# A change to a kernel

A Trainium2 kernel in raw Bass. Each change is traced through the code before it is run; then its result is given, and at the end why.

## The inputs

The reference program's inputs, by name, type and shape:

~~~text
x: float32 [16, 64, 64, 96]
L0_conv_W1: float32 [384, 96]
L0_conv_b1: float32 [384]
L0_conv_W2: float32 [96, 384]
L0_conv_b2: float32 [96]
L0_conv_coef: float32 [384, 3]
L1_conv_W_in: float32 [384, 96]
L1_conv_conv_w: float32 [192, 3]
L1_conv_conv_b: float32 [192]
L1_conv_W_x: float32 [38, 192]
L1_conv_W_dt: float32 [192, 6]
L1_conv_b_dt: float32 [192]
L1_conv_A_log: float32 [192, 16]
L1_conv_D: float32 [192]
L1_conv_W_out: float32 [96, 192]
~~~

## The kernel

This version passes the check below. Parts that the changes do not touch are left out, as marked.

~~~python
from contextlib import ExitStack
import numpy as np
import concourse.bass as bass
from concourse import mybir
F32 = mybir.dt.float32
BF16 = mybir.dt.bfloat16
ALU = mybir.AluOpType
ACT = mybir.ActivationFunctionType
NS, HH, WW, C = 16, 64, 64, 96
L = HH * WW
GROUP = 3
HID = 384
NF = HID // 128
GW, GH = 100, 98
NB = GW // 4
BC = 4 * GH
DI, DSTATE, RANK = 192, 16, 6
T = 512
NC8 = L // T
NJ, NQ = DI // 32, DSTATE // 4
NU = NJ * NQ
NG = NU // 3
NHC, NAV, NHS = 6, 8, 6
XB_H = 8
LEAD = 2
RING = 3
BATCH = 8
OUT_AT = 20
AT = {
    "pe": dict(pb=1, red=5),
    "act": dict(xn=8, y=(18, 6), d=13, mid=23, batch=16),
    "dve": dict(),
    "pool": dict(u=23, bc=(17, 20), y=(18, 9)),
    "sp": dict(rd=(1, 2, 3, 4), ru=(7, 9, 11, 13), cs=(15, 16, 17, 18), dl=20, du=3, x1=19, out=23),
}
LAG = {"pe": 0, "act": 4, "dve": 2, "pool": 1, "sp": 1}
UNRINGED = ("SLD", "WLD", "DLD", "WARM")
BATCHED = ("X", "Z", "DBC", "DT")
def s_steps():
    out = []
    for b in range(HH // XB_H):
        out += [("ST", b), ("SA", b), ("SB", b)]
    return out
def w_steps():
    out = []
    for b in range(NB + 3):
        if b < NB:
            out.append(("W_up", b))
        if 1 <= b <= NB:
            out += [("W_f", b - 1, f) for f in range(NF)]
        if b >= 3 and (b % 2 == 0 or b == NB + 2):
            out.append(("W_dn", (b - 3) // 2))
        if 2 <= b <= NB + 1:
            out.append(("W_2", b - 2))
    return out
def d_steps():
    return [(h, k) for k in range(NC8) for h in ("D_lo", "D_hi")]
W_HEAD = 72
S_LAST, W_FIRST, W_LAST, D_FIRST, D_LAST = 86, 106, 91, 101, 136
X_AT, Z_AT, DBC_AT, DT_AT = (10, 7), (11, 11), 15, 18
KEEP_FREE = tuple(range(9, 11))
PE_US = {"ST": 0.45, "SA": 0.70, "SB": 0.70, "W_up": 0.70, "W_f": 0.71, "W_2": 2.10, "W_dn": 0.75, "D_lo": 1.20, "D_hi": 1.20,
         "X": 2.72, "Z": 0.92, "DBC": 1.82, "DT": 0.50, "OUT": 2.70, "WARM": 0.215}
PE_PB, PE_RED = 0.22, 1.00
WARM_TO = 4.8
OFFSET = {"S": 2, "D": 1}
def even(steps, lo, hi):
    free = [p for p in range(lo, hi + 1) if p % NU not in KEEP_FREE]
    return [(free[i * len(free) // len(steps)], st) for i, st in enumerate(steps)]
def loads(lo, hi, rows):
    load = {}
    for p in range(lo, hi + 1):
        load[p] = PE_PB * (p % 3 == AT["pe"]["pb"]) + PE_RED * ((p - AT["pe"]["red"]) % 3 == 0)
    for p, st in rows:
        if lo <= p <= hi:
            load[p] += PE_US.get(st[0], 0.2)
    return load
def level(steps, lo, hi, rows):
    load = loads(lo, hi, rows)
    groups = {}
    for p in range(lo, hi + 1):
        groups.setdefault((p - 1) // 3, []).append(p)
    for limit in range(300, 1200, 5):
        out, todo = [], list(steps)
        for slots in groups.values():
            room = limit / 100 * len(slots) / 3 - sum(load[p] for p in slots)
            share = room / len(slots)
            for i, p in enumerate(slots):
                while (todo and p % NU not in KEEP_FREE and room >= PE_US[todo[0][0]] / 2
                       and room > share * (len(slots) - 1 - i)):
                    room -= PE_US[todo[0][0]]
                    out.append((p, todo.pop(0)))
        if not todo:
            return out
    raise ValueError("the steps find no place")
def warm(rows):
    load = loads(0, NC8 * NU - 1, rows)
    out = []
    for p in range(3, NC8 * NU, 3):
        short = WARM_TO - load[p] - load[p - 1] - load[p - 2]
        out += [(p, ("WARM", p, i)) for i in range(int(short / PE_US["WARM"]))]
    return out
def mamba_rows(k, z_only=False):
    at = k * NU
    rows = [(at + Z_AT[t], ("Z", k, t)) for t in range(2)]
    if not z_only:
        rows += [(at + X_AT[t], ("X", k, t)) for t in range(2)] + [(at + DBC_AT, ("DBC", k))]
        rows += [(at + DT_AT, ("DT", k, t)) for t in range(2)]
    return rows
def stage_rows(s, w_head, w_tail, d, beside=()):
    rows, w = [], w_steps()
    if s:
        rows += [(0, ("SLD", 0))] + even(s_steps(), 3, S_LAST) + [(S_LAST + 5, ("SG1", 0)), (S_LAST + 10, ("SG2", 0))]
    if d:
        rows += [(D_FIRST - 6, ("DLD", 0)), (D_FIRST - 2, ("DG", 0))] + even(d_steps(), D_FIRST, D_LAST)
        rows += [(D_LAST + 5, ("DG1", 0)), (D_LAST + 10, ("DG2", 0))]
    if w_tail:
        rows += level(w[W_HEAD:], 0, W_LAST, rows + list(beside))
    if w_head:
        rows += [(S_LAST + 4, ("WLD", 0)), (W_FIRST - 3, ("WG", 0))] + even(w[:2], W_FIRST - 8, W_FIRST - 6)
        rows += level(w[2:W_HEAD], W_FIRST, NC8 * NU - 1, rows + list(beside))
    return rows
def padded(rows):
    rows = sorted(rows, key=lambda r: r[0])
    n = sum(st[0] not in UNRINGED for _, st in rows)
    return rows + [(rows[-1][0], ("PAD", i)) for i in range(-n % RING)]
def plan_of(kind):
    rows = []
    for k in range(NC8):
        if kind != "last" or k < NC8 - LEAD:
            rows += mamba_rows(k)
        elif k == NC8 - LEAD:
            rows += mamba_rows(k, True)
        rows.append((k * NU + OUT_AT, ("PAD", -1) if kind == "first" and k == 0 else ("OUT", k)))
    if kind == "last":
        rows.append((NC8 * NU + OUT_AT, ("OUT", NC8)))
        return padded(rows)
    rows = stage_rows(kind != "tail", kind != "tail", True, True, rows) + rows
    return padded(rows + (warm(rows) if kind != "tail" else []))
def plan_before():
    rows = [r for r in stage_rows(False, True, False, False) if r[0] > 140]
    for k in (NC8 - 2, NC8 - 1):
        rows += [r for r in mamba_rows(k) if not (k == NC8 - 2 and r[1][0] == "Z")]
    return padded(rows)
def head_before():
    return [st for p, st in stage_rows(True, True, False, False) if 90 <= p <= 140]
def alone(*streams):
    rows = []
    for steps in streams:
        rows += [(i / len(steps), st) for i, st in enumerate(steps)]
    return padded(rows)
def build(nc, A):
    ctx = ExitStack()
    with ctx:
        def sb(name, shape, dt=F32):
            return ctx.enter_context(nc.sbuf_tensor(name, shape, dt))
        def ps(name, shape):
            return ctx.enter_context(nc.psum_tensor(name, shape, F32))
        def sem(name):
            return ctx.enter_context(nc.semaphore(name))
        t1_d = nc.dram_tensor("t1_scratch", [NS, GW, HH * C], F32, kind="Internal").ap()
        v2_d = nc.dram_tensor("v2_scratch", [NS, HH, GW, C], F32, kind="Internal").ap()
        xt_d = nc.dram_tensor("xt_scratch", [NS, C, L], F32, kind="Internal").ap()
        x1_d = nc.dram_tensor("x1_scratch", [NS, C, L], F32, kind="Internal").ap()
        dl_d = nc.dram_tensor("delta_scratch", [2, DI, T], F32, kind="Internal").ap()
        du_d = nc.dram_tensor("deltax_scratch", [2, DI, T], F32, kind="Internal").ap()
        dc_d = nc.dram_tensor("c_scratch", [2, DSTATE, T], F32, kind="Internal").ap()
# ... lines 168 to 170 left out
        dn_w = sb("dn_w", [GW, 96])
# ... lines 172 to 192 left out
        xb = sb("xb", [128, 2, 4, C])
# ... lines 194 to 199 left out
        rr = sb("rr", [GW, 2, 4, C])
# ... lines 201 to 214 left out
        gnd = sb("gnd", [C, 2])
# ... lines 216 to 246 left out
        py = ps("py", [128, 512])
        ld_w = sem("ld_w")
        sp_passed = sem("sp_passed")
        zset = sem("zset")
        setup_v = sem("setup_v")
        setup_a = sem("setup_a")
        pe_conv = sem("pe_conv")
        cb_free = [sem(f"cb_free{i}") for i in range(RING)]
        xb_ld = [sem("xb_ld0"), sem("xb_ld1")]
        t1_st = sem("t1_st")
        t1_ld = [sem("t1_ld0"), sem("t1_ld1")]
        v2_st = [sem("v2_st0"), sem("v2_st1")]
        rr_ld = [sem("rr_ld0"), sem("rr_ld1")]
        xs_bn = sem("xs_bn")
        x1_bn = sem("x1_bn")
        dve_m = [sem("dve_ms"), sem("dve_md")]
        act_dd = sem("act_dd")
        act_v = [sem("act_vs"), sem("act_vd")]
        xt_st = sem("xt_st")
        xt_ld = [sem("xt_ld0"), sem("xt_ld1")]
        x1_st = [sem("x1_st0"), sem("x1_st1")]
        act_w = sem("act_w")
        pool_w = sem("pool_w")
        pool_s = sem("pool_s")
        pool_d = sem("pool_d")
# ... lines 272 to 290 left out
        pool_hc = sem("pool_hc")
        pe_red = sem("pe_red")
        act_y = sem("act_y")
        act_d = sem("act_d")
        pool_y = sem("pool_y")
        pool_g = sem("pool_g")
        out_st = sem("out_st")
        xtok = A["x"].rearrange("s h w c -> s (h w) c")
        otok = A["out"].rearrange("s h w c -> s (h w) c")
        def tok(ap, s, t0_, n):
            v = ap[bass.ds(s, 1), t0_:t0_ + n, :].rearrange("o t c -> (o t) c")
            return v.rearrange("(i p) c -> p i c", p=128)
        loads = [
            (up_w[:, :, :], A["up_w"]), (up_h[:, :], A["up_h"]), (dn_h[:, :], A["dn_h"]),
            (dn_w[:, :], A["dn_w"]), (ident[:, :], A["ident"]), (gavg[:, :], A["gavg"]),
            (w1t[:, :], A["W1T"]), (w2t[:, :, :], A["W2T"].rearrange("(f p) c -> p f c", p=128)),
            (g2[:, 0, :, 0:C], A["W1"].rearrange("(f p) c -> p f c", p=128)),
            (b1t[:, :], A["b1"]),
            (coef[:, :, :], A["coef"].rearrange("(f p) k -> p f k", p=128)),
# ... lines 310 to 319 left out
            (wdt[32:32 + RANK, :], A["WdtT"]), (wdt[96:96 + RANK, :], A["WdtT"]),
            (wx[:, :, 0:RANK + 2 * DSTATE], A["WxT"].rearrange("(t p) e -> p t e", p=C)),
            (wx[:, :, 96:96 + RANK], A["WxT"][:, 2 * DSTATE:2 * DSTATE + RANK].rearrange("(t p) e -> p t e", p=C)),
        ]
        N_FREE = len(loads) - 2
        HEAD = w_steps()[:W_HEAD] + [("WLD", 0), ("WG", 0)]
        SETUP_STEPS = 3
        N_SETUP = 12
        BEFORE = [alone([("SLD", 0)] + s_steps() + [("SG1", 0), ("SG2", 0)]),
                  alone([("WLD", 0), ("WG", 0)] + w_steps(), [("SLD", 0)] + s_steps()),
                  alone([("DLD", 0), ("DG", 0)] + d_steps() + [("DG1", 0), ("DG2", 0)], head_before()), plan_before()]
        FIRST, FULL, TAIL, LAST = [plan_of(kind) for kind in ("first", "full", "tail", "last")]
        LOOPS = NS - 2
        def ringed(plan):
            return sum(st[0] not in UNRINGED for _, st in plan)
        UF = ringed(FULL)
        starts = [SETUP_STEPS]
        for plan in BEFORE:
            starts.append(starts[-1] + ringed(plan))
        base_full = starts[-1]
        base_tail = base_full + LOOPS * UF
        assert ringed(FIRST) == UF and UF % RING == 0 and all(v % RING == 0 for v in starts)
        class Steps:
            def __init__(self, plan, base, thirds, s, prev=None, whole_w=False):
                self.plan, self.base, self.thirds, self.s, self.prev = plan, base, thirds, s, prev
                self.whole_w = whole_w
                self.at = {st: i for i, st in enumerate(st for _, st in plan if st[0] not in UNRINGED)}
            def find(self, st, user):
                if st in self.at and (st not in HEAD or user in HEAD or self.whole_w):
                    return self.at[st]
                before = {p: i for i, p in enumerate(p for _, p in self.prev if p[0] not in UNRINGED)}
                return before[st] - len(before)
            def sample(self, st):
                if st[0][0] == "W":
                    return self.s + (2 if st in HEAD and not self.whole_w else 1)
                return self.s + OFFSET[st[0][0]]
            def done(self, i):
                return count(pe_conv, self.base + i + 1)
            def freed(self, i):
                return count(cb_free[i % RING], self.thirds + (i // RING + 1))
            def freed_all(self, steps):
                last = [max([i for i in steps if i % RING == p], default=None) for p in range(RING)]
                return [(cb_free[p], self.freed(i)) for p, i in enumerate(last) if i is not None]
        def run(when, unit_fn, step_fn, a_fn, c_fn):
            def iteration(st, chunks, units, last=False):
                todo = list(st.plan)
                for k in chunks:
# ... lines 367 to 374 left out
                for _, step in todo:
                    step_fn(st, step)
            for plan, base, s, whole_w in zip(BEFORE[:3], starts, (-2, -1, -1), (False, True, False)):
                st = Steps(plan, base, base // RING, s, None, whole_w)
                for _, step in plan:
                    step_fn(st, step)
            iteration(Steps(BEFORE[3], starts[3], starts[3] // RING, -1, BEFORE[2]), (NC8 - 2, NC8 - 1), False)
            iteration(Steps(FIRST, base_full, base_full // RING, 0, BEFORE[3]), range(NC8), True)
            for s in range(1, LOOPS):
# ... lines 384 to 388 left out
        def count(sm, v):
            return max(v, 0)
        def ahead(s, k):
            return (s, k + LEAD) if k + LEAD < NC8 else (s + 1, k + LEAD - NC8)
        block = ctx.enter_context(nc.Block())
        @block.sync
        def _(sp):
            for dst, src in loads[:N_FREE]:
                sp.dma_start(dst, src).then_inc(ld_w, 16)
            sp.wait_ge(zset, count(zset, 3))
            sp.sem_inc(sp_passed, 1)
            for dst, src in loads[N_FREE:]:
                sp.dma_start(dst, src).then_inc(ld_w, 16)
            def load_xb(x, b):
                sp.dma_start(xb[:, b % 2], tok(xtok, x, b * T, T)).then_inc(xb_ld[b % 2], 16)
            def load_t1(w, m):
                src = t1_d[bass.ds(w, 1)].rearrange("o w f -> (o w f)").rearrange(
                    "(i p c) -> p i c", p=128, c=C)[:, 5 * m:5 * m + 5, :]
                sp.dma_start(t1r[:, m % 2], src).then_inc(t1_ld[m % 2], 16)
            def load_rr(d, m):
                src = v2_d[bass.ds(d, 1), 4 * m:4 * m + 4].rearrange("o h w c -> (o h) w c").rearrange(
                    "h w c -> w h c")
                sp.dma_start(rr[:, m % 2], src).then_inc(rr_ld[m % 2], 16)
            def load_xt(d, k):
                src = xt_d[bass.ds(d, 1), :, k * T:(k + 1) * T].rearrange("o c t -> (o c) t")
                sp.dma_start(xt[:, k % 2], src).then_inc(xt_ld[k % 2], 16)
            def step(st, key):
                name, b = key[:2]
                if name in BATCHED or name in ("OUT", "PAD", "WARM"):
                    return
                x = st.sample(key)
                i = st.at.get(key)
                if name == "SLD":
                    load_xb(x, 0)
                    load_xb(x, 1)
                if name == "WLD":
                    sp.wait_ge(t1_st, count(t1_st, (x + 1) * 128))
                    sp.sem_inc(sp_passed, 1)
                    load_t1(x, 0)
                    load_t1(x, 1)
                if name == "DLD":
                    sp.wait_ge(v2_st[0], count(v2_st[0], (x + 1) * (16 * 7)))
                    sp.sem_inc(sp_passed, 1)
                    sp.wait_ge(v2_st[1], count(v2_st[1], (x + 1) * (16 * 6)))
                    sp.sem_inc(sp_passed, 1)
                    sp.wait_ge(xt_st, count(xt_st, (x + 1) * 128))
                    sp.sem_inc(sp_passed, 1)
                    for m in range(2):
                        load_rr(x, m)
                        load_xt(x, m)
                if name == "SB":
                    for bank_free, n_free in st.freed_all([i, st.find(("SA", b), key)]):
                        sp.wait_ge(bank_free, n_free)
                        sp.sem_inc(sp_passed, 1)
                    dst = t1_d[bass.ds(x, 1), :, b * XB_H * C:(b + 1) * XB_H * C].rearrange(
                        "o w f -> (o w) f")
                    sp.dma_start(dst, t1s[:, :, :].rearrange("p h c -> p (h c)"))\
                        .then_inc(t1_st, 16)
                    if b + 2 < HH // XB_H:
# ... lines 448 to 460 left out
                    dst = v2_d[x, :, 8 * b:8 * b + rows // 16, :].rearrange("h (e w) c -> e h (w c)", w=4)
                    sp.dma_start(dst, v2s[0:rows, b % 2]).then_inc(v2_st[b % 2], 16)
                if name == "ST":
                    sp.wait_ge(cb_free[i % RING], st.freed(i))
                    sp.sem_inc(sp_passed, 1)
                    dst = xt_d[bass.ds(x, 1), :, b * T:(b + 1) * T].rearrange("o c t -> (o c) t")
                    sp.dma_start(dst, xs[:, :]).then_inc(xt_st, 16)
                if name in ("D_lo", "D_hi"):
                    m = 2 * b + (name == "D_hi")
                    if m + 2 < 2 * NC8:
                        sp.wait_ge(pe_conv, st.done(i))
                        sp.sem_inc(sp_passed, 1)
                        load_rr(x, m + 2)
                if name == "D_hi" and b + 2 < NC8:
                    load_xt(x, b + 2)
                if name == "D_hi":
                    for bank_free, n_free in st.freed_all([i, st.find(("D_lo", b), key)]):
                        sp.wait_ge(bank_free, n_free)
                        sp.sem_inc(sp_passed, 1)
                    dst = x1_d[bass.ds(x, 1), :, b * T:(b + 1) * T].rearrange("o c t -> (o c) t")
                    sp.dma_start(dst, x1s[:, b % 2]).then_inc(x1_st[b % 2], 16)
            def load_x1c(s, k):
                for p in range(2):
                    sp.wait_ge(x1_st[p], count(x1_st[p], (s + 1) * 64))
                    sp.sem_inc(sp_passed, 1)
                sp.wait_ge(act_xn, count(act_xn, (s * NC8 + k) * 2))
                sp.sem_inc(sp_passed, 1)
                src = x1_d[bass.ds(s, 1), :, k * T:(k + 1) * T].rearrange("o c t -> (o c) t")
                sp.dma_start(x1c[:, :], src).then_inc(x1c_ld, 16)
            def load_x1o(s, k):
                src = x1_d[bass.ds(s, 1), :, k * T:(k + 1) * T].rearrange("o c t -> (o c) t")
                sp.dma_start(x1o[:, :], src).then_inc(x1o_ld, 16)
            def a_part(st, k, n):
                s2, k2 = ahead(st.s, k)
# ... lines 495 to 509 left out
            def c_part(st, k, n):
                G = st.s * NC8 + k
                at = AT["sp"]
                if not ((G < -1 or G + 1 >= NS * NC8)):
                    p = (k + 1) % 2
                    if n == at["du"]:
# ... lines 516 to 533 left out
                    for r in range(4):
# ... lines 535 to 541 left out
                        if n == at["cs"][r]:
                            src = dc_d[p].rearrange("(q r) f -> r q f", r=4)[r].partition_broadcast(32)
                            sp.dma_start(cs[rows, p], src).then_inc(cs_ld[p], 16)
                if n == at["out"] and not (G < 1):
                    i = st.at[("OUT", k)]
# ... lines 547 to 562 left out
        def _(pe):
            pe.wait_ge(ld_w, count(ld_w, 16 * len(loads)))
            pe.wait_ge(setup_v, count(setup_v, 5))
            for f in range(NF):
                mm = pe.matmul(cb[0:C, 0, 0:C], g2[:, 0, f, 0:C], g2[:, 1, f, 0:C], start=(f == 0), stop=(f == NF - 1))
            mm.then_inc(pe_conv, 1)
            for f in range(NF):
                mm = pe.matmul(cb[0:C, 1, 0:1], w2t[:, f, :], fcst[:, f:f + 1], start=(f == 0), stop=(f == NF - 1))
            mm.then_inc(pe_conv, 1)
            pe.transpose(cb[0:C, 2, 0:C], ident[0:C, 0:C], ident[0:C, 0:C]).then_inc(pe_conv, 1)
            pe.wait_ge(setup_v, count(setup_v, N_SETUP))
            pe.wait_ge(setup_a, count(setup_a, 2))
            def step(st, key):
# ... lines 576 to 592 left out
                if name in BATCHED:
                    batched(st, key, bank).then_inc(pe_conv, 1)
                    return
                if name == "OUT":
                    out(st, b, bank).then_inc(pe_conv, 1)
                    return
                x = st.sample(key)
                if name == "ST":
                    pe.wait_ge(xb_ld[b % 2], count(xb_ld[b % 2], x * 64 + (b // 2 + 1) * 16))
                    for j in range(4):
                        mm = pe.transpose(bank[0:C, 128 * j:128 * j + 128], xb[:, b % 2, j, :], ident[:, :])
                elif name in ("SA", "SB"):
                    r = int(name == "SB")
                    half = slice(64 * r, 64 * r + 64)
                    mm = pe.matmul(bank[0:GW, 0:4 * C], up_w[half, r, :],
                                   xb[half, b % 2].rearrange("p i c -> p (i c)"), start=True, stop=True)
                elif name in ("SG1", "DG1"):
                    v = int(name == "DG1")
                    pe.wait_ge(dve_m[v], count(dve_m[v], x + 1))
                    mm = pe.matmul(bank[0:C, 0:1], gavg[:, :], mv[:, v, 0:1], start=True, stop=True)
                elif name in ("SG2", "DG2"):
                    v = int(name == "DG2")
                    pe.wait_ge(act_v[v], count(act_v[v], x + 1))
                    mm = pe.matmul(bank[0:C, 0:1], gavg[:, :], vv[:, v:v + 1], start=True, stop=True)
                elif name == "WG":
                    pe.wait_ge(pool_s, count(pool_s, x * 2 + 2))
                    for f in range(NF):
                        mm = pe.matmul(bank[:, f:f + 1], w1t[:, 128 * f:128 * f + 128], gnx[:, 1:2],
                                       start=True, stop=True)
                elif name == "W_up":
                    for e in range(2):
                        i2 = 2 * b + e
                        m = i2 // 5
                        if i2 % 5 == 0 or e == 0:
                            pe.wait_ge(t1_ld[m % 2], count(t1_ld[m % 2], x * 80 + (m // 2 + 1) * 16))
                        mm = pe.matmul(bank[0:C, e * 2 * GH:(e + 1) * 2 * GH], t1r[:, m % 2, i2 % 5, :],
                                       up_h[:, :], start=True, stop=True)
                elif name == "W_f":
                    f = key[2]
                    if f == 0:
                        pe.wait_ge(act_w, count(act_w, x * 2 + 2))
                    mm = pe.matmul(bank[:, 0:BC], w1a[:, 128 * f:128 * f + 128], xu[:, b % 2, :],
                                   start=True, stop=True)
                elif name == "W_2":
                    for j in range(4):
                        for f in range(NF):
                            mm = pe.matmul(bank[0:GH, C * j:C * j + C], g2[:, b % 2, f, GH * j:GH * j + GH],
                                           w2c[:, f, :], start=(f == 0), stop=(f == NF - 1))
                elif name == "W_dn":
                    for e in range(2 * b, min(2 * b + 2, NB)):
                        half = slice(HH * (e % 2), HH * (e % 2) + HH)
                        mm = pe.matmul(bank[half, 0:4 * C], dn_h[:, :], vr[:, e % 2, :], start=True, stop=True)
                elif name == "DG":
                    pe.wait_ge(pool_w, count(pool_w, x * 2 + 2))
                    mm = pe.matmul(bank[0:C, 0:1], wlin[:, :], gnd[:, 1:2], start=True, stop=True)
                elif name in ("D_lo", "D_hi"):
                    hf = int(name == "D_hi")
                    m = 2 * b + hf
                    if hf == 0:
                        pe.wait_ge(xt_ld[b % 2], count(xt_ld[b % 2], x * 64 + (b // 2 + 1) * 16))
                    pe.wait_ge(rr_ld[m % 2], count(rr_ld[m % 2], x * 128 + (m // 2 + 1) * 16))
                    o = bank[0:C, 0:4 * 96].rearrange("c (h w) -> c h w", h=4)
                    pe.matmul(o[:, :, 0:WW], wtot[:, :],
                              xt[:, b % 2, hf * 256:hf * 256 + 256].rearrange("c (h w) -> c h w", h=4),
                              start=True, stop=False, skip_group_check=True)
                    for j in range(4):
                        mm = pe.matmul(o[:, j, :], rr[:, m % 2, j, :], dn_w[:, :], start=False, stop=(j == 3),
                                       skip_group_check=True)
                mm.then_inc(pe_conv, 1)
            def batched(st, key, bank):
                name, k = key[:2]
                s2, k2 = ahead(st.s, k)
                G2 = s2 * NC8 + k2
                if name == "X":
                    t = key[2]
                    pe.wait_ge(act_xn, count(act_xn, G2 * 2 + 2))
                    for tap in range(3):
                        mm = pe.matmul(bank[0:C, :], wtap[:, tap, t, :], xn[:, k2 % 2, tap:tap + T],
                                       start=(tap == 0), stop=(tap == 2))
                    return mm
                if name == "Z":
                    t = key[2]
                    return pe.matmul(bank[0:C, :], winz[:, C * t:C * t + C], xn[:, (k + 1) % 2, 2:T + 2],
                                     start=True, stop=True)
                if name == "DBC":
                    for t in range(2):
                        mm = pe.matmul(bank[:, :], wx[:, t, :], xcs[:, k2 % 4, t, :], start=(t == 0), stop=(t == 1))
                    return mm
                t = key[2]
                rows = slice(32 + 64 * t, 32 + 64 * t + RANK)
                return pe.matmul(bank[0:C, :], wdt[rows, C * t:C * t + C], dbc[rows, :], start=True, stop=True)
            def out(st, k, bank):
                G = st.s * NC8 + k
                p = (k - 1) % 4
                pe.wait_ge(pool_g, count(pool_g, G * 2))
                pe.wait_ge(x1o_ld, count(x1o_ld, G * 16))
                for b in range(4):
                    tb = slice(128 * b, 128 * b + 128)
                    o = bank[:, C * b:C * b + C]
                    for t in range(2):
                        pe.matmul(o, xcs[:, p, t, tb], wo[:, t, :], start=(t == 0), stop=False)
                    mm = pe.matmul(o, x1o[:, tb], ident[0:C, 0:C], start=False, stop=True)
                return mm
            def spread_b(G, k, g):
                if g == 0:
                    pe.wait_ge(pool_bc, count(pool_bc, G * 2 + 2))
                pe.wait_ge(dve_bu, count(dve_bu, G * NG + g))
                pe.matmul(pb[:, :], selb[:, g % NQ, :], bc3[:, k % 4, :], start=True, stop=True).then_inc(pe_b, 1)
            def reduce(s, k, g):
                G = s * NC8 + k
                hf, q = g // NQ, g % NQ
                pe.wait_ge(pool_hc, count(pool_hc, G * NU + 3 * g + 3))
                if q == 0:
                    pe.wait_ge(act_y, count(act_y, G * 2 + hf))
                for j in range(3):
                    mm = pe.matmul(py[32 * j:32 * j + 32, :], rsel[:, :], hc[:, (3 * g + j) % NHC, :],
                                   start=(q == 0), stop=(q == NQ - 1), skip_group_check=True)
                mm.then_inc(pe_red, 1)
            def unit(s, k, n):
                G = s * NC8 + k
                if G == 0 and n == 0:
                    spread_b(G, k, 0)
                if n % 3 == AT["pe"]["pb"]:
                    if n // 3 + 1 < NG:
                        spread_b(G, k, n // 3 + 1)
                    elif not (G + 1 == NS * NC8):
                        spread_b(G + 1, k + 1, 0)
                if n % 3 == AT["pe"]["red"] % 3 and n >= AT["pe"]["red"]:
                    reduce(s, k, (n - AT["pe"]["red"]) // 3)
            def c_part(st, k, n):
                G = st.s * NC8 + k
                late = n + NU - AT["pe"]["red"]
                if late < NU and late % 3 == 0 and not (G < 1):
                    reduce(st.s + (k - 1) // NC8, (k - 1) % NC8, late // 3)
            run(lambda row: row[0], unit, step, lambda st, k, n: None, c_part)
        @block.scalar
        def _(act):
            act.wait_ge(ld_w, count(ld_w, 16 * len(loads)))
            act.activation(nega[:, :, :], nega[:, :, :], ACT.Exp).then_inc(setup_a, 1)
            act.activation(selb[:, :, :].rearrange("p q m -> p (q m)"), sels, ACT.Copy).then_inc(setup_a, 1)
            act.wait_ge(setup_v, count(setup_v, N_SETUP))
            n_dd = [0]
            def step(st, key):
                if key[0] in UNRINGED or key[0] in ("PAD", "DG"):
                    return
                name, b = key[:2]
                i = st.at[key]
                bank = cb[:, i % RING]
                fr = cb_free[i % RING]
                if name in BATCHED:
                    batched(st, key, i)
                    return
                if name == "OUT":
                    G = st.s * NC8 + b
# ... lines 747 to 750 left out
                x = st.sample(key)
                if name in ("SG1", "DG1"):
                    v = int(name == "DG1")
                    act.wait_ge(dve_m[v], count(dve_m[v], x + 1))
                    act.wait_ge(pe_conv, st.done(i))
                    act.activation(mg[:, v:v + 1], bank[0:C, 0:1], ACT.Copy, scale=-1.0).then_inc(fr, 1)
                    act.wait_ge(fr, st.freed(i))
                    n_dd[0] += 1
                    act.activation(dd[:, v:v + 1], mg[:, v:v + 1], ACT.Square, bias=mv[:, v, 0:1]).then_inc(act_dd, 1)
                    act.wait_ge(act_dd, count(act_dd, n_dd[0]))
                    act.activation(vv[:, v:v + 1], dd[:, v:v + 1], ACT.Identity, bias=mv[:, v, 1:2]).then_inc(act_v[v], 1)
                    return
                if name in ("SG2", "DG2"):
                    v = int(name == "DG2")
                    act.wait_ge(pe_conv, st.done(i))
                    act.activation(ve[:, v:v + 1], bank[0:C, 0:1], ACT.Identity, bias=eps[:, :]).then_inc(fr, 1)
                    return
                if name == "WG":
                    act.wait_ge(pool_s, count(pool_s, x * 2 + 2))
                    act.wait_ge(pe_conv, st.done(i))
                    act.wait_ge(pool_w, count(pool_w, x * 2))
                    act.activation(w1a[:, :], w1t[:, :], ACT.Copy, scale=gnx[:, 0:1]).then_inc(act_w, 1)
                    act.activation(gnd[:, :], gnx[:, :], ACT.Copy).then_inc(act_w, 1)
                    return
                out = None
                if name in ("SA", "SB"):
# ... lines 777 to 779 left out
                    out = t1s[:, :, :].rearrange("p (i r) c -> p i r c", r=2)[:, :, par, :]
                    src = bank[0:GW, 0:4 * C].rearrange("p (i c) -> p i c", i=4)
                elif name == "W_up":
                    out, src = xu[:, b % 2, :], bank[0:C, 0:BC]
                elif name == "W_2":
                    out, src = vr[:, b % 2, :], bank[0:GH, 0:4 * C]
                elif name == "W_dn":
                    act.wait_ge(v2_st[b % 2], count(v2_st[b % 2], x * (16 * (7 - b % 2)) + (b // 2) * 16))
                    rows = HH * min(2, NB - 2 * b)
                    out, src = v2s[0:rows, b % 2, :], bank[0:rows, 0:4 * C]
                elif name == "ST":
                    act.wait_ge(xt_st, count(xt_st, x * 128 + b * 16))
                    act.wait_ge(xs_bn, count(xs_bn, x * 8 + b))
                    out, src = xs[:, :], bank[0:C, :]
                if out is not None:
                    act.wait_ge(pe_conv, st.done(i))
                    act.activation(out, src, ACT.Copy).then_inc(fr, 1)
                elif name == "W_f":
                    f = key[2]
                    act.wait_ge(pe_conv, st.done(i))
                    if b == 0 and f == 0:
                        w = st.find(("WG", 0), key)
                        act.wait_ge(cb_free[w % RING], st.freed(w))
                    act.activation(g2[:, b % 2, f, :], bank[:, 0:BC], ACT.Square, bias=b1a[:, f:f + 1]).then_inc(fr, 1)
                elif name in ("D_lo", "D_hi"):
                    hf = int(name == "D_hi")
                    act.wait_ge(pe_conv, st.done(i))
                    if b == 0:
                        g = st.find(("DG", 0), key)
                        act.wait_ge(cb_free[g % RING], st.freed(g))
                    act.wait_ge(x1_st[b % 2], count(x1_st[b % 2], x * 64 + (b // 2) * 16))
                    act.wait_ge(x1_bn, count(x1_bn, x * 8 + b - 1))
                    act.activation(x1s[:, b % 2, 256 * hf:256 * hf + 256].rearrange("c (h w) -> c h w", h=4),
                                   bank[0:C, 0:384].rearrange("c (h w) -> c h w", h=4)[:, :, 0:WW],
                                   ACT.Identity, bias=cst[:, 0:1]).then_inc(fr, 1)
            def batched(st, key, i):
                name, k = key[:2]
                s2, k2 = ahead(st.s, k)
                G2 = s2 * NC8 + k2
                bank = cb[0:C, i % RING, :]
                full = cb[:, i % RING, :]
                fr = cb_free[i % RING]
                if name == "X":
                    t = key[2]
                    act.wait_ge(pe_conv, st.done(i))
                    act.activation(xcs[:, k2 % 4, t, :], bank, ACT.Silu, bias=tapb[:, t:t + 1]).then_inc(fr, 1)
                elif name == "Z":
                    t = key[2]
                    act.wait_ge(pool_g, count(pool_g, (G2 - LEAD) * 2))
                    act.wait_ge(pe_conv, st.done(i))
                    act.activation(zs[:, (k + 1) % 2, t, :], bank, ACT.Silu).then_inc(fr, 1)
                elif name == "DBC":
                    act.wait_ge(dc_st, count(dc_st, G2 * 16))
                    act.wait_ge(pe_conv, st.done(i))
                    act.wait_ge(pool_bc, count(pool_bc, G2 * 2))
                    act.activation(bc3[0:DSTATE, k2 % 4, :], full[0:DSTATE, :], ACT.Copy).then_inc(act_hi, 1)
                    act.activation(dbc[:, :], full, ACT.Copy).then_inc(fr, 1)
                else:
                    t = key[2]
                    act.wait_ge(du_st, count(du_st, G2 * 16))
                    act.wait_ge(pe_conv, st.done(i))
                    act.activation(dlt[:, t, :], bank, ACT.Softplus, bias=bdt[:, t:t + 1]).then_inc(fr, 1)
            def unit(s, k, n):
                G = s * NC8 + k
                j = 3 * (n // 12) + n % 3
                q = n // 3 % NQ
                if n == 0:
                    act.wait_ge(rd_ld[k % 2], count(rd_ld[k % 2], s * (4 * 64) + (k // 2 + 1) * 64))
                act.wait_ge(dve_h, count(dve_h, G * NU + n + 1 - NAV))
                act.activation(av[:, n % NAV, :], rep_d[:, k % 2, j, :], ACT.Exp, scale=nega[:, q, j:j + 1])\
                    .then_inc(act_a, 1)
            def a_part(st, k, n):
# ... lines 852 to 863 left out
                act.wait_ge(act_xn, count(act_xn, G2 * 2))
                act.activation(xn[:, k2 % 2, 0:2], zero2[:, :] if k2 == 0 else xn[:, (k2 - 1) % 2, T:T + 2], ACT.Copy)\
                    .then_inc(act_xn, 1)
                act.wait_ge(x1c_ld, count(x1c_ld, (G2 + 1) * 16))
                act.activation(xn[:, k2 % 2, 2:T + 2], x1c[:, :], ACT.Identity,
                               bias=gna[:, 1:2], scale=gna[:, 0:1]).then_inc(act_xn, 1)
            def when(row):
                if row[1][0] in ("X", "Z"):
                    return row[1][1] * NU + AT["act"]["batch"]
                return row[0] + LAG["act"]
            def c_part(st, k, n):
                if n == AT["act"]["d"] and 0 <= st.s * NC8 + k + 1 < NS * NC8:
                    for hf in range(2):
                        xc = xcs[:, (k + 1) % 4, hf, :]
                        act.wait_ge(pool_u, count(pool_u, st.s * NC8 + k + 2))
                        act.activation(xc, xc, ACT.Copy, scale=dskip[:, hf:hf + 1]).then_inc(act_d, 1)
                G = st.s * NC8 + k - (AT["act"]["y"].index(n) if n in AT["act"]["y"] else 0)
                if n in AT["act"]["y"] and not (G < 0) and not (n == AT["act"]["y"][0] and k == NC8):
                    hf = AT["act"]["y"].index(n)
                    act.wait_ge(pool_y, count(pool_y, G * 2 + hf))
                    act.wait_ge(pe_red, count(pe_red, G * NG + (hf + 1) * NQ))
                    act.activation(yv[:, :], py[0:C, :], ACT.Copy).then_inc(act_y, 1)
            run(when, unit, step, a_part, c_part)
        @block.vector
        def _(dve):
# ... lines 889 to 896 left out
            def setup(ins):
                n_set[0] += 1
                ins.then_inc(setup_v, 1)
                dve.wait_ge(setup_v, count(setup_v, n_set[0]))
# ... lines 901 to 909 left out
            dve.wait_ge(setup_a, count(setup_a, 2))
            setup(dve.tensor_scalar(nega[:, :, :], nega[:, :, :], -1.0, None, ALU.mult))
            dve.wait_ge(pe_conv, count(pe_conv, 3))
            dve.tensor_copy(wlin[:, :], cb[0:C, 0, 0:C]).then_inc(cb_free[0], 1)
            dve.tensor_tensor(cbase[:, :], cb[0:C, 1, 0:1], b2t[:, :], ALU.add).then_inc(cb_free[1], 1)
            dve.tensor_copy(spare[:, 2:3], cb[0:C, 2, 0:1]).then_inc(cb_free[2], 1)
            assert n_set[0] == N_SETUP
            def step(st, key):
                name, b = key[:2]
                if name in ("SLD", "WLD", "DLD", "WARM", "SG1", "SG2", "DG1", "DG2") or name in BATCHED or name == "OUT":
                    return
                i = st.at[key]
                bank = cb[:, i % RING]
                fr = cb_free[i % RING]
                if name == "PAD":
                    dve.wait_ge(pe_conv, st.done(i))
                    dve.tensor_copy(spare[:, i % RING:i % RING + 1], bank[0:C, 0:1]).then_inc(fr, 1)
                    return
                x = st.sample(key)
                if name == "ST":
                    dve.wait_ge(fr, st.freed(i))
                    dve.bn_stats(bst[:, 0, b, :], xs[:, :]).then_inc(xs_bn, 1)
                    if b == 7:
                        dve.wait_ge(xs_bn, count(xs_bn, x * 8 + 8))
                        dve.wait_ge(act_v[0], count(act_v[0], x))
                        dve.bn_aggr(mv[:, 0, :], bst[:, 0].rearrange("c a b -> c (a b)")).then_inc(dve_m[0], 1)
                elif name == "D_hi":
                    for bank_free, n_free in st.freed_all([i, st.find(("D_lo", b), key)]):
                        dve.wait_ge(bank_free, n_free)
                    dve.bn_stats(bst[:, 1, b, :], x1s[:, b % 2, :]).then_inc(x1_bn, 1)
                    if b == 7:
                        dve.wait_ge(x1_bn, count(x1_bn, x * 8 + 8))
                        dve.wait_ge(act_v[1], count(act_v[1], x))
                        dve.bn_aggr(mv[:, 1, :], bst[:, 1].rearrange("c a b -> c (a b)")).then_inc(dve_m[1], 1)
                elif name == "WG":
                    dve.wait_ge(pe_conv, st.done(i))
                    dve.tensor_tensor(b1a[:, :], bank[:, 0:NF], b1t[:, :], ALU.add).then_inc(fr, 1)
                elif name == "DG":
                    dve.wait_ge(pe_conv, st.done(i))
                    dve.tensor_tensor(cst[:, :], bank[0:C, 0:1], cbase[:, :], ALU.add).then_inc(fr, 1)
            def unit(s, k, n):
                G = s * NC8 + k
# ... lines 952 to 961 left out
                dve.wait_ge(act_a, count(act_a, G * NU + n + 1))
                start = state[:, g, n % 3:n % 3 + 1] if k > 0 else zero_state[:, 0:1]
                dve.tensor_tensor_scan(hs[:, n % NHS, :], av[:, n % NAV, :], b3[:, n % 3, :], start, ALU.mult, ALU.add)\
                    .then_inc(dve_h, 1)
            run(lambda row: row[0] + LAG["dve"], unit, step, lambda st, k, n: None, lambda st, k, n: None)
        @block.gpsimd
        def _(pool):
            pool.wait_ge(zset, count(zset, 3))
            def step(st, key):
                if key[0] == "DLD":
                    x = st.sample(key)
                    pool.wait_ge(act_w, count(act_w, x * 2 + 2))
                    pool.tensor_tensor(wtot[:, :], wlin[:, :], gnd[:, 0:1].broadcast_to([C, C]), ALU.mult).then_inc(pool_w, 1)
                    pool.wait_ge(pool_w, count(pool_w, x * 2 + 1))
                    pool.tensor_tensor(wtot[:, :], wtot[:, :], ident[0:C, 0:C], ALU.add).then_inc(pool_w, 1)
                if key[0] in ("SG2", "DG2"):
                    v = int(key[0] == "DG2")
                    x = st.sample(key)
                    i = st.at[key]
                    pool.wait_ge(cb_free[i % RING], st.freed(i))
                    if v:
                        pool.wait_ge(act_gn, count(act_gn, x))
                    else:
                        pool.wait_ge(act_w, count(act_w, x * 2))
                    gn = gn1 if v else gnx
                    made = pool_d if v else pool_s
                    pool.tensor_tensor(gn[:, 0:1], ve[:, v:v + 1], mhalf[:, :], ALU.pow).then_inc(made, 1)
                    pool.wait_ge(made, count(made, x * 2 + 1))
                    pool.tensor_tensor(gn[:, 1:2], mg[:, v:v + 1], gn[:, 0:1], ALU.mult).then_inc(made, 1)
            def unit(s, k, n):
                G = s * NC8 + k
                g = n // 3
                if n == 0:
                    pool.wait_ge(cs_ld[k % 2], count(cs_ld[k % 2], s * (4 * 64) + (k // 2 + 1) * 64))
                if n % 3 == 0:
                    pool.wait_ge(pe_red, count(pe_red, G * NG + g + 1 - NHC // 3))
                pool.wait_ge(dve_h, count(dve_h, G * NU + n + 1))
                pool.tensor_tensor(hc[:, n % NHC, :], hs[:, n % NHS, :], cs[:, k % 2, g % NQ, :], ALU.mult)\
                    .then_inc(pool_hc, 1)
                if n % 3 == 2:
                    pool.tensor_copy(state[:, g, :], hs[:, n % NHS - 2:n % NHS + 1, T - 1]).then_inc(pool_st, 1)
            def a_part(st, k, n):
                if n in AT["pool"]["bc"]:
                    s2, k2 = ahead(st.s, k)
                    G2 = s2 * NC8 + k2
                    if st.s >= 0:
# ... lines 1008 to 1010 left out
                        if n == AT["pool"]["y"][0]:
                            pool.wait_ge(pool_g, count(pool_g, (G2 - LEAD) * 2 + 1))
                    else:
                        pool.wait_ge(pool_s, count(pool_s, 4))
                        pool.wait_ge(pool_u, count(pool_u, G2))
# ... lines 1016 to 1030 left out
            def c_part(st, k, n):
# ... lines 1032 to 1034 left out
                G = st.s * NC8 + k - hf
# ... lines 1036 to 1046 left out
    def up(n):
        j, w = np.arange(n)[:, None], np.arange(64)[None, :]
        a = np.exp(2j * np.pi * k * (j / n - w / 64)[..., None]).sum(-1).real
        return (a + 2 * np.cos(2 * np.pi * 32 * j / n) * (-1.0) ** w) / 64
    def down(n):
        i, j = np.arange(64)[:, None], np.arange(n)[None, :]
        a = np.exp(2j * np.pi * k * (i / 64 - j / n)[..., None]).sum(-1).real
        return (a + np.cos(2 * np.pi * 32 * j / n) * (-1.0) ** i) / n
# ... lines 1055 to 1059 left out
    dn_w = np.zeros((GW, 96), np.float32)
    dn_w[:, 0:64] = down(GW).T
    return up_w, up_h, down(GH).T.astype(np.float32), dn_w
def selectors():
    sel = np.zeros((96, 2 * NQ, 128), np.float32)
    for q in range(2 * NQ):
        for m in range(128):
            for part in range(3):
                sel[32 * part + 4 * q + m // 32, q, m] = 1
    rsel = np.tile(np.eye(32, dtype=np.float32), (4, 1))
    return sel.reshape(96, -1), rsel
def kernel(**inputs):
# ... lines 1072 to 1074 left out
    up_w, up_h, dn_h, dn_w = resampling()
# ... lines 1076 to 1092 left out
    aps = {k[3:]: nc.dram_tensor(k, a.shape, mybir.dt.from_np(a.dtype), kind="ExternalInput").ap()
           for k, a in arrays.items()}
    aps["out"] = nc.dram_tensor("out", (NS, HH, WW, C), F32, kind="ExternalOutput").ap()
# ... lines 1096 to 1099 left out
~~~

## The check

Each version is built for the chip and then run in the instruction-level simulator with its race detector on. The run must end, and the outputs must be finite and agree with the reference within bounds. A version can fail by a data race, a semaphore race, a deadlock, NaN or inf, wrong values, a read of memory that it has not written, or a refusal by the build. The simulator fills memory that was never written with NaN and refuses most reads of bytes that still belong to an earlier tile. The race detector takes semaphore waits and drains, with what follows from them, as order. Queue order serves between TensorE's matmuls and transposes, except in the row-tile case below; on another engine it does not order a compute instruction's write after an earlier compute instruction's read, whatever the distance. It also counts as data races, when nothing orders them, two engines on one PSUM bank and 32-partition quadrant, reads included; two matmuls from different row tiles of one tiling mode into one bank and quadrant; and two Pool instructions in which different Q7 cores both read or both write the same 16 partitions, the cores being counted from each operand's start partition. A wait on an engine's compute instruction covers its earlier compute instructions. Most reads of SBUF or PSUM bytes last written under another tensor's name are refused, padding included.

## Change 1, to the kernel above

~~~diff
--- before.py
+++ after.py
@@ -34,7 +34,7 @@
     "sp": dict(rd=(1, 2, 3, 4), ru=(7, 9, 11, 13), cs=(15, 16, 17, 18), dl=20, du=3, x1=19, out=23),
 }
 LAG = {"pe": 0, "act": 4, "dve": 2, "pool": 1, "sp": 1}
-UNRINGED = ("SLD", "WLD", "DLD", "WARM")
+UNRINGED = ("SLD", "WLD", "DLD", "DW", "WARM")
 BATCHED = ("X", "Z", "DBC", "DT")
 def s_steps():
     out = []
@@ -63,6 +63,7 @@
          "X": 2.72, "Z": 0.92, "DBC": 1.82, "DT": 0.50, "OUT": 2.70, "WARM": 0.215}
 PE_PB, PE_RED = 0.22, 1.00
 WARM_TO = 4.8
+DW_AT = 60
 OFFSET = {"S": 2, "D": 1}
 def even(steps, lo, hi):
     free = [p for p in range(lo, hi + 1) if p % NU not in KEEP_FREE]
@@ -112,7 +113,7 @@
     if s:
         rows += [(0, ("SLD", 0))] + even(s_steps(), 3, S_LAST) + [(S_LAST + 5, ("SG1", 0)), (S_LAST + 10, ("SG2", 0))]
     if d:
-        rows += [(D_FIRST - 6, ("DLD", 0)), (D_FIRST - 2, ("DG", 0))] + even(d_steps(), D_FIRST, D_LAST)
+        rows += [(DW_AT, ("DW", 0)), (D_FIRST - 6, ("DLD", 0)), (D_FIRST - 2, ("DG", 0))] + even(d_steps(), D_FIRST, D_LAST)
         rows += [(D_LAST + 5, ("DG1", 0)), (D_LAST + 10, ("DG2", 0))]
     if w_tail:
         rows += level(w[W_HEAD:], 0, W_LAST, rows + list(beside))
@@ -256,7 +257,7 @@
         t1_st = sem("t1_st")
         t1_ld = [sem("t1_ld0"), sem("t1_ld1")]
         v2_st = [sem("v2_st0"), sem("v2_st1")]
-        rr_ld = [sem("rr_ld0"), sem("rr_ld1")]
+        rr_ld = [sem(f"rr_ld{p}") for p in range(4)]
         xs_bn = sem("xs_bn")
         x1_bn = sem("x1_bn")
         dve_m = [sem("dve_ms"), sem("dve_md")]
@@ -297,6 +298,8 @@
         out_st = sem("out_st")
         xtok = A["x"].rearrange("s h w c -> s (h w) c")
         otok = A["out"].rearrange("s h w c -> s (h w) c")
+        def rows_of(m):
+            return rr[:, m % 4] if m % 4 < 2 else xb[0:GW, m % 4 - 2]
         def tok(ap, s, t0_, n):
             v = ap[bass.ds(s, 1), t0_:t0_ + n, :].rearrange("o t c -> (o t) c")
             return v.rearrange("(i p) c -> p i c", p=128)
@@ -326,7 +329,7 @@
         SETUP_STEPS = 3
         N_SETUP = 12
         BEFORE = [alone([("SLD", 0)] + s_steps() + [("SG1", 0), ("SG2", 0)]),
-                  alone([("WLD", 0), ("WG", 0)] + w_steps(), [("SLD", 0)] + s_steps()),
+                  alone([("WLD", 0), ("WG", 0)] + w_steps() + [("DW", 0)], [("SLD", 0)] + s_steps()),
                   alone([("DLD", 0), ("DG", 0)] + d_steps() + [("DG1", 0), ("DG2", 0)], head_before()), plan_before()]
         FIRST, FULL, TAIL, LAST = [plan_of(kind) for kind in ("first", "full", "tail", "last")]
         LOOPS = NS - 2
@@ -408,7 +411,7 @@
             def load_rr(d, m):
                 src = v2_d[bass.ds(d, 1), 4 * m:4 * m + 4].rearrange("o h w c -> (o h) w c").rearrange(
                     "h w c -> w h c")
-                sp.dma_start(rr[:, m % 2], src).then_inc(rr_ld[m % 2], 16)
+                sp.dma_start(rows_of(m), src).then_inc(rr_ld[m % 4], 16)
             def load_xt(d, k):
                 src = xt_d[bass.ds(d, 1), :, k * T:(k + 1) * T].rearrange("o c t -> (o c) t")
                 sp.dma_start(xt[:, k % 2], src).then_inc(xt_ld[k % 2], 16)
@@ -433,9 +436,10 @@
                     sp.sem_inc(sp_passed, 1)
                     sp.wait_ge(xt_st, count(xt_st, (x + 1) * 128))
                     sp.sem_inc(sp_passed, 1)
-                    for m in range(2):
+                    for m in range(4):
                         load_rr(x, m)
-                        load_xt(x, m)
+                        if m < 2:
+                            load_xt(x, m)
                 if name == "SB":
                     for bank_free, n_free in st.freed_all([i, st.find(("SA", b), key)]):
                         sp.wait_ge(bank_free, n_free)
@@ -467,10 +471,10 @@
                     sp.dma_start(dst, xs[:, :]).then_inc(xt_st, 16)
                 if name in ("D_lo", "D_hi"):
                     m = 2 * b + (name == "D_hi")
-                    if m + 2 < 2 * NC8:
+                    if m + 4 < 2 * NC8:
                         sp.wait_ge(pe_conv, st.done(i))
                         sp.sem_inc(sp_passed, 1)
-                        load_rr(x, m + 2)
+                        load_rr(x, m + 4)
                 if name == "D_hi" and b + 2 < NC8:
                     load_xt(x, b + 2)
                 if name == "D_hi":
@@ -643,20 +647,22 @@
                         half = slice(HH * (e % 2), HH * (e % 2) + HH)
                         mm = pe.matmul(bank[half, 0:4 * C], dn_h[:, :], vr[:, e % 2, :], start=True, stop=True)
                 elif name == "DG":
-                    pe.wait_ge(pool_w, count(pool_w, x * 2 + 2))
+                    pe.wait_ge(act_w, count(act_w, x * 2 + 2))
                     mm = pe.matmul(bank[0:C, 0:1], wlin[:, :], gnd[:, 1:2], start=True, stop=True)
                 elif name in ("D_lo", "D_hi"):
                     hf = int(name == "D_hi")
                     m = 2 * b + hf
+                    if m == 0:
+                        pe.wait_ge(pool_w, count(pool_w, x * 2 + 2))
                     if hf == 0:
                         pe.wait_ge(xt_ld[b % 2], count(xt_ld[b % 2], x * 64 + (b // 2 + 1) * 16))
-                    pe.wait_ge(rr_ld[m % 2], count(rr_ld[m % 2], x * 128 + (m // 2 + 1) * 16))
+                    pe.wait_ge(rr_ld[m % 4], count(rr_ld[m % 4], x * 64 + (m // 4 + 1) * 16))
                     o = bank[0:C, 0:4 * 96].rearrange("c (h w) -> c h w", h=4)
                     pe.matmul(o[:, :, 0:WW], wtot[:, :],
                               xt[:, b % 2, hf * 256:hf * 256 + 256].rearrange("c (h w) -> c h w", h=4),
                               start=True, stop=False, skip_group_check=True)
                     for j in range(4):
-                        mm = pe.matmul(o[:, j, :], rr[:, m % 2, j, :], dn_w[:, :], start=False, stop=(j == 3),
+                        mm = pe.matmul(o[:, j, :], rows_of(m)[:, j, :], dn_w[:, :], start=False, stop=(j == 3),
                                        skip_group_check=True)
                 mm.then_inc(pe_conv, 1)
             def batched(st, key, bank):
@@ -731,7 +737,6 @@
             act.activation(nega[:, :, :], nega[:, :, :], ACT.Exp).then_inc(setup_a, 1)
             act.activation(selb[:, :, :].rearrange("p q m -> p (q m)"), sels, ACT.Copy).then_inc(setup_a, 1)
             act.wait_ge(setup_v, count(setup_v, N_SETUP))
-            n_dd = [0]
             def step(st, key):
                 if key[0] in UNRINGED or key[0] in ("PAD", "DG"):
                     return
@@ -812,6 +817,7 @@
                     act.activation(x1s[:, b % 2, 256 * hf:256 * hf + 256].rearrange("c (h w) -> c h w", h=4),
                                    bank[0:C, 0:384].rearrange("c (h w) -> c h w", h=4)[:, :, 0:WW],
                                    ACT.Identity, bias=cst[:, 0:1]).then_inc(fr, 1)
+            n_dd = [0]
             def batched(st, key, i):
                 name, k = key[:2]
                 s2, k2 = ahead(st.s, k)
@@ -916,7 +922,7 @@
             assert n_set[0] == N_SETUP
             def step(st, key):
                 name, b = key[:2]
-                if name in ("SLD", "WLD", "DLD", "WARM", "SG1", "SG2", "DG1", "DG2") or name in BATCHED or name == "OUT":
+                if name in ("SLD", "WLD", "DLD", "DW", "WARM", "SG1", "SG2", "DG1", "DG2") or name in BATCHED or name == "OUT":
                     return
                 i = st.at[key]
                 bank = cb[:, i % RING]
@@ -968,7 +974,7 @@
         def _(pool):
             pool.wait_ge(zset, count(zset, 3))
             def step(st, key):
-                if key[0] == "DLD":
+                if key[0] == "DW":
                     x = st.sample(key)
                     pool.wait_ge(act_w, count(act_w, x * 2 + 2))
                     pool.tensor_tensor(wtot[:, :], wlin[:, :], gnd[:, 0:1].broadcast_to([C, C]), ALU.mult).then_inc(pool_w, 1)
~~~

### Trace

1. The diff in order.
   - `UNRINGED` gains "DW".
   - `DW_AT = 60` places a ("DW", 0) row in every plan that `stage_rows` gives a D stage.
   - `rr_ld` grows from 2 to 4 semaphores.
   - `rows_of(m)` maps m%4 of 0, 1 to `rr` and of 2, 3 to `xb[0:GW, 0..1]`.
   - `BEFORE[1]` appends DW after `w_steps()`.
   - `load_rr` targets `rows_of(m)` and `rr_ld[m % 4]`. DLD loads four row blocks, and D steps load m+4.
   - PE: DG waits on `act_w`, D_lo with m == 0 waits on `pool_w`, the `rr_ld` target becomes `x*64 + (m//4+1)*16`, and the weights come from `rows_of(m)`.
   - `n_dd` moves below `step` in the scalar block.
   - DVE skips DW. Pool builds `wtot` at DW instead of DLD.

2. Shapes. `rr` is [100, 2, 4, 96] F32 and `xb` is [128, 2, 4, 96] F32. `rr[:, m%4]` is taken only for 0 and 1, so it stays in bounds. `xb[0:100, m%4-2]` gives [100, 4, 96], the shape of the load source "w h c". As a stationary operand, `rows_of(m)[:, j, :]` is [100, 96] from partition 0, as is `dn_w`. The row tile and dtype do not change. The DMA fills all 100 partitions that are read, under the name `xb`.

3. `rr_ld` arithmetic. There are 16 blocks per sample and 4 per semaphore, hence 64 per sample. For x=0: m=0 waits 16 on semaphore 0, m=6 waits 32 on semaphore 2, m=15 waits 64 on semaphore 3. For x=1, m=2 waits 80. Loads: DLD issues m=0..3, and D steps with m=0..11 issue 4..15. Within a sample, each later load on a semaphore follows `sp.wait_ge(pe_conv, st.done(i))` for m, and PE had waited for load m before it. So within a sample two loads never share a semaphore in flight, which the Trainium skill's DMA page warns about.

4. Does DLD overwrite `xb` while the S stage still uses it? S steps end by row 86 and DLD is at 95, with the same lag on sync. SB with b=7 makes sync wait `st.freed_all([i, SA 7])`. That increment is ACT's read after `pe_conv`, so SA/SB matmuls 7 and all earlier PE reads of `xb` are complete. The last `load_xb` (b=7) was itself awaited by PE in ST. This pair is ordered.

5. Does SLD of the next iteration overwrite `xb` while D reads it? SLD at row 0 has no wait of its own. The last readers are m=14 (`xb[.,0]`) and m=15 (`xb[.,1]`). Sync's D_hi b=7 step, at row 136 or before, waits `freed_all` on D_lo 7 and D_hi 7 before storing `x1s`. Both frees follow `pe_conv` for those matmuls. SLD is issued later on the same queue, so the wait covers it. Loads 14 and 15 are covered too, since PE waited for them.

6. Prologue overlap on `xb`. BEFORE[0] is S for sample 0. BEFORE[1] runs the W steps beside all S steps of sample 1, whose final SB waits again on frees. BEFORE[2] runs D beside `head_before()`, rows 90 to 140. Those hold SG1, SG2, WLD, WG and W steps, and no ST, SA, SB or SLD. BEFORE[3] has rows above 140 only, and FIRST starts with SLD after BEFORE[2]'s D_hi 7. TAIL has no S stage. No overlap exists in any plan.

7. Contents at the early loads. Blocks 2 and 3 are now loaded at DLD, after `v2_st[0] >= (x+1)*112`, `v2_st[1] >= (x+1)*96` and `xt_st`. The 7 + 6 stores of v2 are all complete, so every block is written.

8. DW's sample and its waits. `sample(("DW",0))` takes `OFFSET["D"]`, so x = s+1. It waits `act_w >= 2x+2`, made by WG of sample s+1 in the preceding iteration (W head is s+2). In BEFORE[1], s=-1, WG has `whole_w` and so x=0, and DW waits 2, which that WG supplies. WG there waits `pool_w >= 0`. In BEFORE[2], WG of x=1 waits `pool_w >= 2`, already produced by DW. TAIL has x=15, whose WG was in the last full iteration. No cycle appears.

9. `wtot` is now rewritten at row 60. Can this precede the previous sample's D matmuls, rows 101 to 136 one iteration back? `act_w` from WG (row 103) does not cover them. Pool's `unit` does. By k=2, n=12 it has waited `pe_red >= G*8 + g - 1`, values reached only by reduces of this iteration, which PE issues after those matmuls. A wait on PE covers its earlier instructions. For FIRST the same holds against BEFORE[2]. The previous Pool add into `wtot` is covered by PE's `pool_w` wait at m == 0, hence also by that `pe_red`. For x=0 there are no earlier readers.

10. `wtot` before its read: D_lo m=0 waits `pool_w >= 2x+2`, ahead of the first matmul, and every later D matmul follows on PE. DG reads only `wlin` and `gnd`. `act_w >= 2x+2` is the increment on the `gnd` write itself. `wlin` was released through `cb_free[0]` before PE reused bank 0.

11. `gnd` overwritten too early? ACT's WG for x=s+2 waits `pe_conv` of WG at row 103, which counts past DG at row 99. In BEFORE[2], DG sits at 1/20 = 0.05 and WG is the fourth entry of roughly thirty, so DG is first. Pool's read is covered by `pool_w >= 2*(s+2)`.

12. Remaining places. `n_dd` is a closure cell assigned before `run` calls `step`, so moving it is harmless. `loads` charges 0.2 for DW, which may shift tail W steps, but their range still ends at row 91 and their counts do not change. Sync falls through on DW with `i` None unused, ACT skips through `UNRINGED`, and DVE skips by name. PE's opening lines of `step` are left out, so its skip of DW cannot be read. Two extra semaphores are small against the 256 on the core, of which some are reserved.

13. Weighing. The riskiest new access is `load_xb` at SLD over the `xb` blocks read by D matmuls 14 and 15. It is closed by the `freed_all` wait in sync's D_hi branch. Next is the earlier `wtot` rewrite, closed by Pool's `pe_red` wait. The printed lines show no fault, so the forecast is a pass, with the unseen PE skip as the residual doubt.

Verdict before the run: it passes the check (chance of passing: 87 in 100).

### Result

The version passed the check. It also gave the right result on a Trainium2 chip.

## Why change 1 passed

A near version failed with a data race:

~~~text
RaceCondition: Single-core race (core 0)
WRITE(gnd) without proper synchronization with prior op READ(gnd) which is PE instruction #567, but this WRITE is only synchronized with PE instructions through #566.
Prior Instruction I-11355 :  PE Matmult wait:S[act_w]>=2 out=[dt.float32@cb_set:[[1536, 96], [1, 1]]] in=[dt.float32@gnd_set+1:[[2, 96], [1, 1]], dt.float32@wlin_set:[[96, 96], [1, 96]]] start_tensor_calc=True stop_tensor_calc=True tile_size=(128, 128) tile_position=(0, 0)  update:S[pe_conv]++1
Current Instruction I-38659 : ACT Activation out=[dt.float32@gnd_set:[[2, 96], [1, 2]]] in=[dt.float32@gnx_set:[[2, 96], [1, 2]], 0, 1, 0] func=ActivationFunctionType.Copy  update:S[act_w]++1
~~~

From that version to this one:

~~~diff
--- before.py
+++ after.py
@@ -330,6 +330,6 @@
         N_SETUP = 12
         BEFORE = [alone([("SLD", 0)] + s_steps() + [("SG1", 0), ("SG2", 0)]),
-                  alone([("WLD", 0), ("WG", 0)] + w_steps(), [("SLD", 0)] + s_steps()),
-                  alone([("DW", 0), ("DLD", 0), ("DG", 0)] + d_steps() + [("DG1", 0), ("DG2", 0)], head_before()), plan_before()]
+                  alone([("WLD", 0), ("WG", 0)] + w_steps() + [("DW", 0)], [("SLD", 0)] + s_steps()),
+                  alone([("DLD", 0), ("DG", 0)] + d_steps() + [("DG1", 0), ("DG2", 0)], head_before()), plan_before()]
         FIRST, FULL, TAIL, LAST = [plan_of(kind) for kind in ("first", "full", "tail", "last")]
         LOOPS = NS - 2
~~~

The easiest place to break was `gnd`, which ACT's WG rewrites with `act.activation(gnd[:, :], gnx[:, :], ACT.Copy)` while PE's DG reads `gnd[:, 1:2]`. ACT's only PE order there is `act.wait_ge(pe_conv, st.done(i))`, which covers DG only if DG stands before WG in the plan.

`alone` places a step at i / len. In `BEFORE[2]` the D stream is DLD, DG, 16 D steps, DG1, DG2, so it has 20 entries and DG sits at 1/20 = 0.05. WG is fourth in `head_before()`, at 3/n. That puts DG first for any n below 60.

The near version put ("DW", 0) in front. The stream then had 21 entries and DG moved to 2/21, about 0.095. WG comes first once n is 32 or more. The message fits: the WRITE(gnd) is ordered with PE only through #566, and the READ(gnd) is #567, a matmul of `gnd` and `wlin` that waits `act_w` >= 2 as DG does. #566 is likely WG's last matmul.

Moving DW to the end of `BEFORE[1]` restores DG's place. DW is unringed, so no ring count changes. In the looped plans DG at row 99 precedes WG at row 103. The new readers of `xb` are closed by `freed_all` in sync's D_hi branch.

The trace in hindsight. The forecast was right. Step 11 decided it: it compared "DG sits at 1/20 = 0.05" with WG as fourth of "roughly thirty", the very order that the near version lost. That length was an estimate, since `level` was not run by hand; the near failure implies at least 32, and 3/n stays above 0.05 below 60. Step 12 left PE's skip of DW open because those lines are left out, and the pass settles it. Step 9 leaned on how the left-out lines of `iteration` interleave steps with units; its value checks, since g = 4 gives G*8 + 3. Step 13 ranked the `xb` reload and `wtot` above `gnd`, which was the tighter margin.

To carry over. When a step is added to a plan that spaces entries by index over length, recompute the merged order of every pair ordered only by a cumulative count such as `pe_conv`, in the prologue plans as well as the loop.
